# A change to a kernel

A Trainium2 kernel in raw Bass. Each change is traced through the code before it is run; then its result is given, and at the end why.

## The inputs

From the reference program:

~~~python
kernel_name = 'mk_flamingo_gated_d1_seqx_r4_1e1a6c'
~~~

The reference program's inputs, by name, type and shape:

~~~text
x: float32 [8, 256, 512]
ctx_2048: float32 [8, 256, 512]
g_xattn: float32 [1]
g_ffn: float32 [1]
L0_xattn_theta_w: float32 [128, 256]
L0_xattn_theta_b: float32 [128]
L0_xattn_phi_w: float32 [128, 256]
L0_xattn_phi_b: float32 [128]
L0_xattn_g_w: float32 [128, 256]
L0_xattn_g_b: float32 [128]
L0_xattn_ln_gamma: float32 [128, 512]
L0_xattn_ln_beta: float32 [128, 512]
L0_xattn_out_w: float32 [256, 128]
L0_xattn_out_b: float32 [256]
L0_ffn_w1: float32 [2048, 512]
L0_ffn_w2: float32 [2048, 512]
L0_ffn_w3: float32 [512, 2048]
~~~

## The kernel

This version passes the check below. Parts that the changes do not touch are left out, as marked.

~~~python
from contextlib import ExitStack
import concourse.bass as bass
from concourse import mybir
F32 = mybir.dt.float32
BF16 = mybir.dt.bfloat16
ALU = mybir.AluOpType
ACT = mybir.ActivationFunctionType
AX_X = mybir.AxisListType.X
P = 128
ROUND = 1.5 * 2.0 ** 23
LN_EPS = 1e-5
RMS_EPS = 1e-6
QUANT_EPS = 1e-5
QMAX = 127.0
def wait_apart(eng, sem, value, passed):
    eng.wait_ge(sem, value)
    eng.sem_inc(passed, 1)
class Tally:
    def __init__(self, sem):
        self.sem, self.n, self.moved = sem, 0, 0
    def inc(self, ins):
        ins.then_inc(self.sem, 1)
        self.n += 1
    def value(self):
        return self.moved + self.n
    def wait(self, eng):
        eng.wait_ge(self.sem, self.value())
    def enter(self, turns, per_turn):
        self.moved, self.start, self.per_turn = turns * per_turn, self.n, per_turn
    def leave(self, total_turns):
        assert self.n - self.start == self.per_turn, (self.n, self.start, self.per_turn)
        self.moved = 0
        self.n = self.start + self.per_turn * total_turns
def gated_cross_attention_bitffn(nc, x, ctx_in, gates_in, biases_in, theta_wt, phi_wt, g_wt, gamma, beta, out_wt, w1t, w2t, w3t,
                                 out):
    B, D, T = x.shape
    L = theta_wt.shape[1]
    FF = w1t.shape[1]
    DH = D // P
    TC = T // P
    NT = B * DH
    KI = T // P
    KF = FF // P
    FC = FF // 512
    WCOLS = KI * FF
    WCH = WCOLS // 4
    WAB = WCOLS // 8
# ... lines 48 to 53 left out
    with ExitStack() as ctx:
        def sb(name, shape, dt=F32):
            return ctx.enter_context(nc.sbuf_tensor(name, shape, dt))
        def ps(name, shape, dt=F32):
            return ctx.enter_context(nc.psum_tensor(name, shape, dt))
        def sem(name):
            return ctx.enter_context(nc.semaphore(name))
# ... lines 61 to 69 left out
        prob = sb("prob", [P, TC, T])
# ... lines 71 to 83 left out
        ident = sb("ident", [P, P])
# ... lines 85 to 103 left out
        wmean = sb("wmean", [P, 3])
# ... lines 105 to 111 left out
        hsc = sb("hsc", [P, 8])
        dq = sb("dq", [P, 2])
        S1 = WCOLS
        h_sb = [stage[:, k * FF:(k + 1) * FF] for k in range(2)]
        hT_sb = stage[:, 2 * FF:2 * FF + FF // 2].bitcast(BF16)
        hq = stage[:, 3 * FF:3 * FF + FF // 2].bitcast(BF16)
# ... lines 118 to 123 left out
        banks = [ps(f"bank{n}", [P, 512]) for n in range(8)]
        b_th, b_ph, b_gt = banks[0], banks[1], banks[2]
        b_sc = [banks[0], banks[1], banks[3], banks[4]]
        b_pt = banks[5:7]
        b_at = [banks[3], banks[4]]
        b_st = banks[7]
        b_u1 = [banks[0], banks[2]]
        b_u2 = [banks[1], banks[3]]
        b_hT = [banks[4], banks[5]]
        b_dn = banks[6]
        b_xT = banks[7]
        (consts_loaded, ident_made, gates_ready, xvar_ready, xrstd_ready, xn_ready, xc_made, proj_done, th_ready,
# ... lines 136 to 147 left out
        small_loaded, proj_w_loaded = sem("small_loaded"), sem("proj_w_loaded")
# ... lines 149 to 155 left out
        dve_chain, pool_chain = sem("dve_chain"), sem("pool_chain")
        s12_ready = sem("s12_ready")
        xnm_ready = sem("xnm_ready")
        waits_passed = sem("waits_passed")
        NSMALL, NPROJ, NCONST = 2, 3, 3
        block = ctx.enter_context(nc.Block())
        @block.sync
        def _(sp):
# ... lines 164 to 206 left out
        def _(pool):
# ... lines 208 to 217 left out
            def inv_root(dst, src, ready, n, done):
                pool.wait_ge(ready, n)
                nc.gpsimd.tensor_tensor(dst, src, neghalf[:, 0:src.shape[1]], ALU.pow).then_inc(done, 1)
            def residual(b, s, turn):
                pool.wait_ge(x_loaded[s], 16 * turn)
                pool.wait_ge(c_loaded[s], 16 * turn)
                for o in range(DH):
                    if not (isinstance(b, int) and b == 0 and o == 0):
                        wait_apart(pool, xc_made, 2 * b + o, waits_passed)
                    nc.gpsimd.tensor_scalar(xtmp[:, :], c_sb[:, s, o], biases[:, 3 + o:4 + o], tg[:, 0:1], ALU.add, ALU.mult)\
                        .then_inc(pool_chain, 1)
                    link.n += 1
                    link.wait(pool)
                    nc.gpsimd.tensor_tensor(x2[:, bass.ds((2 * b + o) * T, T)], xtmp[:, :], x_sb[:, s, o], ALU.add)\
                        .then_inc(xc_made, 1)
            def weight_round(k, chunks):
                for c in chunks:
                    if c == 0:
                        wait_apart(pool, winv_ready, k + 1, waits_passed)
                    src = stage[:, (k % 2) * WCOLS + c * WCH:(k % 2) * WCOLS + (c + 1) * WCH]
                    nc.gpsimd.tensor_scalar(src, src, winv[:, 0:1], ROUND, ALU.mult, ALU.add).then_inc(wround_done, 1)
            def x_norm(b, s):
                for o in range(DH):
                    nc.gpsimd.tensor_scalar(xn[:, o], x_sb[:, s, o], xnm[:, o:o + 1], xrs[:, o:o + 1],
                                            ALU.add, ALU.mult).then_inc(xn_ready, 1)
            def tx_root(i):
                inv_root(tsc[:, 5:6], tsc[:, 4:5], txvar_ready, i + 1, txrstd_ready)
            def normalise(i, chunks):
                if chunks[0] == 0:
                    wait_apart(pool, rsum_ready, i + 1, waits_passed)
                for c in chunks:
                    nc.gpsimd.tensor_scalar(prob[:, c], prob[:, c], rsum[:, c:c + 1], 1.0, ALU.mult, ALU.mult)\
                        .then_inc(pnorm_ready, 1)
            def step(i, s, turn, before=True, weight=None):
                inv_root(xrs[:, :], xve[:, :], xvar_ready, i + 2, xrstd_ready)
                if weight is not None:
                    weight_round(weight, (0, 1))
                pool.wait_ge(xrstd_ready, i + 2)
                wait_apart(pool, proj_done, 3 * i + 3, waits_passed)
                x_norm(i + 1, 1 - s)
                if weight is not None:
                    weight_round(weight, (2, 3))
                residual(i + 1, 1 - s, turn + s)
                normalise(i, (0, 1))
                if before:
                    tx_root(i - 1)
                normalise(i, (2, 3))
            pool.wait_ge(small_loaded, 16 * NSMALL)
            inv_root(xrs[:, :], xve[:, :], xvar_ready, 1, xrstd_ready)
            pool.wait_ge(xrstd_ready, 1)
            x_norm(0, 0)
            pool.wait_ge(gates_ready, 1)
            residual(0, 0, 1)
            step(0, 0, 1, before=False)
# ... lines 272 to 276 left out
            def prep_quant(u):
                wait_apart(pool, fqs_ready, u + 1, waits_passed)
                for k in range(2):
                    nc.gpsimd.tensor_scalar(y_sb[:, k], y_sb[:, k], fsc[:, 11, k:k + 1], ROUND, ALU.mult, ALU.add)\
                        .then_inc(pool_chain, 1)
                    link.n += 1
                if not (isinstance(u, int) and u == 0):
                    wait_apart(pool, xt_done, u, waits_passed)
                wait_apart(pool, pool_chain, link.value(), waits_passed)
                nc.gpsimd.tensor_scalar(xq, y_sb.rearrange("p k t -> p (k t)"), -ROUND, 1.0, ALU.add, ALU.mult)\
                    .then_inc(xq_ready, 1)
            def root_h(t):
                inv_root(hsc[:, 3:4], hsc[:, 2:3], hms_ready, t + 1, hr_ready)
            def hidden_quant(t, k):
                if not (isinstance(t, int) and t == 0):
                    wait_apart(pool, hT_done, 2 * t, waits_passed)
                wait_apart(pool, qs_ready, t + 1, waits_passed)
                for half in range(2):
                    part = h_sb[k][:, half * FF // 2:(half + 1) * FF // 2]
                    nc.gpsimd.tensor_scalar(part, part, hsc[:, 5:6], ROUND, ALU.mult, ALU.add).then_inc(pool_chain, 1)
                    link.n += 1
                for half in range(2):
                    if half == 0:
                        wait_apart(pool, pool_chain, link.value() - 1, waits_passed)
                    else:
                        wait_apart(pool, pool_chain, link.value(), waits_passed)
                    nc.gpsimd.tensor_scalar(hq[:, half * FF // 2:(half + 1) * FF // 2],
                                            h_sb[k][:, half * FF // 2:(half + 1) * FF // 2], -ROUND, 1.0,
                                            ALU.add, ALU.mult).then_inc(hq_ready, 1)
            def pair(u, last=False):
                if not last:
# ... lines 308 to 313 left out
                if not last:
                    prep_quant(u + 1)
                root_h(2 * u + 1)
                hidden_quant(2 * u + 1, 1)
            def prep_root(u):
                inv_root(fsc[:, 1], fsc[:, 0], fvar_ready, 2 * u + 2, frstd_ready)
            def prep_root_square(u):
                inv_root(fsc[:, 3], fsc[:, 2], fms_ready, u + 1, fr_ready)
# ... lines 322 to 336 left out
        def _(act):
            for dst, src in ((theta_w, theta_wt), (phi_w, phi_wt), (g_w, g_wt)):
                act.dma_start(dst[:, :, :], src.rearrange("(h p) l -> p h l", p=P)).then_inc(proj_w_loaded, 16)
            act.dma_start(biases[:, :], biases_in).then_inc(small_loaded, 16)
            act.dma_start(gates[:, :], gates_in.rearrange("(a n) -> a n", a=1).to_broadcast([P, 2]))\
                .then_inc(small_loaded, 16)
            act.wait_ge(small_loaded, 16 * NSMALL)
            nc.scalar.activation(tg[:, :], gates[:, :], ACT.Tanh).then_inc(gates_ready, 1)
            def weight_abs(k, c):
                if c % 2 == 0:
                    act.wait_ge(w_loaded[c // 2], 16 * (k + 1))
                if c == 0:
                    if not (isinstance(k, int) and k == 0):
                        wait_apart(act, wpart_ready, k, waits_passed)
                src = stage[:, bass.ds((k % 2) * WCOLS + c * WAB, WAB)]
                nc.scalar.activation(wq[:, bass.ds(k * WCOLS + c * WAB, WAB)], src, ACT.Abs,
# ... lines 353 to 359 left out
            def evac_x(u, bank=b_xT):
                act.wait_ge(xt_done, u + 1)
                nc.scalar.copy(xT, bank[:, :].bitcast(BF16)).then_inc(xT_ready, 1)
            def relu(i):
                act.wait_ge(hn_ready, i + 1)
                nc.scalar.activation(z[:, :], hn[:, :], ACT.Relu).then_inc(z_ready, 1)
# ... lines 366 to 371 left out
            def step(i, s, before=True, older=True, weight=None):
                half = 4 * (1 - s)
                def piece(n):
                    if weight is not None:
                        weight_abs(weight, half + n)
                act.wait_ge(proj_done, 3 * i + 1)
                nc.scalar.activation(th[:, :], b_th[:, :], ACT.Identity, bias=biases[:, 0:1]).then_inc(th_ready, 1)
                piece(0)
                act.wait_ge(proj_done, 3 * i + 2)
                nc.scalar.activation(ph[:, :], b_ph[:, :], ACT.Identity, bias=biases[:, 1:2]).then_inc(ph_ready, 1)
                if older:
                    relu(i - 2)
                piece(1)
                act.wait_ge(proj_done, 3 * i + 3)
                nc.scalar.copy(gs[:, s], b_gt[:, :]).then_inc(g_ready, 1)
                piece(2)
                if i_is_last(i):
                    center(0, 0)
                    center(0, 1)
                if before:
                    evac_p(i - 1)
                if i_is_last(i):
                    evac_x(0, banks[5])
                piece(3)
                for c in range(TC):
                    if c == 0 and not (isinstance(i, int) and i == 0):
                        act.wait_ge(rsum_ready, i)
                    act.wait_ge(smax_ready, 4 * i + c + 1)
                    nc.scalar.activation(prob[:, c], b_sc[c][:, :], ACT.Exp, bias=nmax[:, c:c + 1],
                                         accum_out=esum[:, c:c + 1]).then_inc(exp_done, 1)
# ... lines 402 to 408 left out
            def silu(t, k, c, u):
                if c == 0 and k == 0:
                    act.wait_ge(s12_ready, 2 * u + 2)
                act.wait_ge(up1_done, 4 * t + c + 1)
                bank = b_u1[0 if isinstance(t, int) and t == 0 else c % 2]
                nc.scalar.activation(sil[:, c % 2], bank[:, :], ACT.Silu, scale=s12[:, 0, k:k + 1])\
                    .then_inc(sil_done, 1)
            def square(t, k, c):
                act.wait_ge(hm_done, 4 * t + c + 1)
                if c == 0 and not (isinstance(t, int) and t == 0):
                    act.wait_ge(hms_ready, t)
                if c > 0:
                    act.wait_ge(sq_done, 4 * t + c)
                nc.scalar.activation(junk, h_sb[k][:, c * 512:(c + 1) * 512], ACT.Square,
                                     accum_out=ssq[:, c:c + 1]).then_inc(sq_done, 1)
            def evac_h(t):
                for half, ready in enumerate((hTa_ready, hTb_ready)):
                    act.wait_ge(hT_done, 2 * t + 1 + half)
                    nc.scalar.copy(hT_sb[:, half * FF // 2:(half + 1) * FF // 2], b_hT[half][:, :].bitcast(BF16))\
                        .then_inc(ready, 1)
            def tile(t, k, u, before=True, prep=True):
                silu(t, k, 0, u)
                silu(t, k, 1, u)
                square(t, k, 0)
                silu(t, k, 2, u)
                square(t, k, 1)
                if before:
                    evac_h(t - 1)
                silu(t, k, 3, u)
                square(t, k, 2)
                square(t, k, 3)
                if k == 0 and prep:
                    center(u + 1, 0)
                    center(u + 1, 1)
                if k == 1 and prep:
                    evac_x(u + 1)
            silu(0, 0, 0, 0)
            relu(B - 2)
            silu(0, 0, 1, 0)
            square(0, 0, 0)
            evac_p(B - 1)
            square(0, 0, 1)
            silu(0, 0, 2, 0)
            square(0, 0, 2)
            silu(0, 0, 3, 0)
# ... lines 454 to 465 left out
        def _(dve):
            link = Tally(dve_chain)
            V = nc.vector
            def x_stats(b, s, turn):
                dve.wait_ge(x_loaded[s], 16 * turn)
                for o in range(DH):
                    link.inc(V.bn_stats(xst[:, o], x_sb[:, s, o]))
                wait_apart(dve, dve_chain, link.value(), waits_passed)
                for o in range(DH):
                    link.inc(V.bn_aggr(xmv[:, o], xst[:, o]))
                link.wait(dve)
                if not (isinstance(b, int) and b == 0):
                    dve.wait_ge(xn_ready, 2 * b)
                V.tensor_scalar(xnm[:, :], xmv[:, :, 0], -1.0, None, ALU.mult).then_inc(xnm_ready, 1)
                V.tensor_scalar(xve[:, :], xmv[:, :, 1], LN_EPS, None, ALU.add).then_inc(xvar_ready, 1)
            def row_max(i, c):
                dve.wait_ge(sc_done, 4 * i + c + 1)
                V.tensor_reduce(nmax[:, c:c + 1], b_sc[c][:, :], AX_X, ALU.max, negate=True)\
                    .then_inc(smax_ready, 1)
# ... lines 485 to 490 left out
            def weight_clip(k, c):
                dve.wait_ge(wround_done, 4 * k + c + 1)
                dst = wq[:, bass.ds(k * WCOLS + c * WCH, WCH)]
                src = stage[:, bass.ds((k % 2) * WCOLS + c * WCH, WCH)]
                link.inc(V.tensor_scalar(dst, src, ROUND, 1.0, ALU.subtract, ALU.min))
                link.wait(dve)
                V.tensor_scalar(dst, dst, -1.0, None, ALU.max).then_inc(wq_done, 1)
            def weight_part(k):
                dve.wait_ge(wabs_done, 8 * k + 8)
                V.tensor_reduce(wpart[:, :], wsum[:, :], AX_X, ALU.add).then_inc(wpart_ready, 1)
            def tx_var(i):
                dve.wait_ge(var_done, i + 1)
                V.tensor_scalar(tsc[:, 4:5], b_st[:, 1:2], LN_EPS, None, ALU.add).then_inc(txvar_ready, 1)
            def tx_norm(i):
                dve.wait_ge(txrstd_ready, i + 1)
                dve.wait_ge(gam_done, i + 1)
                V.scalar_tensor_tensor(hn[:, :], hn[:, :], tsc[:, 5:6], bet[:, :], ALU.mult, ALU.add)\
                    .then_inc(hn_ready, 1)
            def add_out(i):
                for o in range(DH):
                    dve.wait_ge(out_done, 2 * i + o + 1)
                    dve.wait_ge(xc_made, 2 * i + o + 1)
                    at = x2[:, bass.ds((2 * i + o) * T, T)]
                    V.scalar_tensor_tensor(at, b_at[o][:, :], tg[:, 0:1], at, ALU.mult, ALU.add).then_inc(x2_ready, 1)
            def tx_mean(i):
                dve.wait_ge(tx_done, i + 1)
                link.inc(V.bn_stats(tst[:, :], b_gt[:, :]))
                wait_apart(dve, dve_chain, link.value(), waits_passed)
                link.inc(V.bn_aggr(tmv[:, :], tst[:, :]))
                link.wait(dve)
                V.tensor_tensor(tsc[:, 0:1], tmv[:, 0:1], biases[:, 2:3], ALU.add).then_inc(lmean_ready, 1)
            def tx_dev(i):
                dve.wait_ge(mu_done, i + 1)
                link.inc(V.tensor_tensor(tsc[:, 1:2], biases[:, 2:3], b_st[:, 0:1], ALU.subtract))
                link.wait(dve)
                link.inc(V.tensor_tensor(tsc[:, 2:3], tmv[:, 0:1], tsc[:, 1:2], ALU.add))
                link.wait(dve)
                V.scalar_tensor_tensor(tsc[:, 3:4], tsc[:, 2:3], tsc[:, 2:3], tmv[:, 1:2], ALU.mult, ALU.add)\
                    .then_inc(dev_ready, 1)
            def tx_gamma(i):
                if not (isinstance(i, int) and i == 0):
                    dve.wait_ge(z_ready, i)
                V.scalar_tensor_tensor(hn[:, :], b_gt[:, :], tsc[:, 1:2], gam[:, :], ALU.add, ALU.mult)\
                    .then_inc(gam_done, 1)
            def sum_inverse(i):
                dve.wait_ge(exp_done, 4 * i + 4)
                V.reciprocal(rsum[:, :], esum[:, :]).then_inc(rsum_ready, 1)
            def step(i, s, turn, before=True, older=True, weight=None):
                if weight is not None and s == 1:
                    weight_part(weight)
                if older:
                    tx_var(i - 2)
                x_stats(i + 1, 1 - s, turn + s)
                if older:
                    tx_norm(i - 2)
                if weight is not None and s == 1:
                    weight_scale(weight)
                if older:
                    add_out(i - 2)
                if weight is not None:
                    for c in ((2, 3), (0, 1))[s]:
                        weight_clip(weight, c)
                if before:
                    tx_mean(i - 1)
                row_max(i, 0)
                row_max(i, 1)
                if before:
                    tx_dev(i - 1)
                row_max(i, 2)
                row_max(i, 3)
                if before:
                    tx_gamma(i - 1)
                sum_inverse(i)
            x_stats(0, 0, 1)
            step(0, 0, 1, before=False, older=False)
            dve.wait_ge(gates_ready, 1)
# ... lines 567 to 569 left out
            PER = 4 * 2 + 4 * 2 + 1 + 4
# ... lines 571 to 573 left out
                step(2 * j, 0, j + 1, weight=j - 2)
                link.leave(B // 2 - 2)
            def fix_factors():
                link.inc(V.tensor_scalar(fk[:, :], wmean[:, :], 1.0 / QMAX, None, ALU.mult))
                link.wait(dve)
                link.inc(V.tensor_scalar(fk[:, 2:3], fk[:, 2:3], tg[:, 1:2], None, ALU.mult))
                link.wait(dve)
            def x2_tile(t):
                return x2[:, bass.ds(t * T, T)]
            def row_stats(u, k):
                link.inc(V.bn_stats(fst[:, k], x2_tile(2 * u + k)))
            def prep_mean(u):
                wait_apart(dve, dve_chain, link.value(), waits_passed)
                for k in range(2):
                    link.inc(V.bn_aggr(fmv[:, k], fst[:, k]))
                link.wait(dve)
                V.tensor_scalar(fsc[:, 12], fmv[:, :, 0], -1.0, None, ALU.mult).then_inc(fvar_ready, 1)
                V.tensor_scalar(fsc[:, 0], fmv[:, :, 1], LN_EPS, None, ALU.add).then_inc(fvar_ready, 1)
            def prep_square(u):
                dve.wait_ge(frstd_ready, u + 1)
                link.inc(V.tensor_tensor(fsc[:, 4], fmv[:, :, 1], fsc[:, 1], ALU.mult))
                link.wait(dve)
                link.inc(V.tensor_tensor(fsc[:, 5], fsc[:, 4], fsc[:, 1], ALU.mult))
                link.wait(dve)
                V.tensor_scalar(fsc[:, 2], fsc[:, 5], RMS_EPS, None, ALU.add).then_inc(fms_ready, 1)
            def prep_max(u, k):
                dve.wait_ge(y_ready, 2 * u + 1 + k)
                link.inc(V.tensor_reduce(fsc[:, 6, k:k + 1], y_sb[:, k], AX_X, ALU.max, apply_absolute_value=True))
            def prep_scale(u, n):
                if n == 0:
                    dve.wait_ge(fr_ready, u + 1)
                else:
                    link.wait(dve)
                if n == 0:
                    link.inc(V.tensor_tensor(fsc[:, 7], fsc[:, 1], fsc[:, 3], ALU.mult))
                elif n == 1:
                    link.inc(V.tensor_tensor(fsc[:, 8], fsc[:, 6], fsc[:, 7], ALU.mult))
                elif n == 2:
                    link.inc(V.tensor_scalar(fsc[:, 9], fsc[:, 8], QUANT_EPS, None, ALU.max))
                elif n == 3:
                    link.inc(V.reciprocal(fsc[:, 10], fsc[:, 9]))
                else:
                    V.scalar_tensor_tensor(fsc[:, 11], fsc[:, 10], QMAX, fsc[:, 7], ALU.mult, ALU.mult)\
                        .then_inc(fqs_ready, 1)
            def set_scales(u):
                V.tensor_scalar(s12[:, 0], fsc[:, 9], fk[:, 0:1], None, ALU.mult).then_inc(s12_ready, 1)
                V.tensor_scalar(s12[:, 1], fsc[:, 9], fk[:, 1:2], None, ALU.mult).then_inc(s12_ready, 1)
                dve.wait_ge(s12_ready, 2 * u + 2)
            def hmul(t, k, c):
                dve.wait_ge(up2_done, 4 * t + c + 1)
                dve.wait_ge(sil_done, 4 * t + c + 1)
                if c == 0 and not (isinstance(t, int) and t < 2):
                    dve.wait_ge(hq_ready, 2 * (t - 1))
                bank = b_u2[0 if isinstance(t, int) and t == 0 else c % 2]
                V.scalar_tensor_tensor(h_sb[k][:, c * 512:(c + 1) * 512], bank[:, :], s12[:, 1, k:k + 1],
                                       sil[:, c % 2], ALU.mult, ALU.mult).then_inc(hm_done, 1)
            def absmax(t, k, c):
                dve.wait_ge(hm_done, 4 * t + c + 1)
                link.inc(V.tensor_reduce(m4[:, c:c + 1], h_sb[k][:, c * 512:(c + 1) * 512], AX_X, ALU.max,
                                         apply_absolute_value=True))
            def mean_square(t):
                dve.wait_ge(sq_done, 4 * t + 4)
                link.inc(V.tensor_reduce(hsc[:, 1:2], ssq[:, :], AX_X, ALU.add))
                link.wait(dve)
                V.tensor_scalar(hsc[:, 2:3], hsc[:, 1:2], 1.0 / FF, RMS_EPS, ALU.mult, ALU.add).then_inc(hms_ready, 1)
            def hidden_scale(t, k):
                link.inc(V.tensor_reduce(hsc[:, 0:1], m4[:, :], AX_X, ALU.max))
                mean_square(t)
                dve.wait_ge(hr_ready, t + 1)
                link.inc(V.tensor_scalar(hsc[:, 4:5], hsc[:, 0:1], hsc[:, 3:4], QUANT_EPS, ALU.mult, ALU.max))
                link.wait(dve)
                link.inc(V.reciprocal(hsc[:, 6:7], hsc[:, 4:5]))
                link.wait(dve)
                V.scalar_tensor_tensor(hsc[:, 5:6], hsc[:, 6:7], QMAX, hsc[:, 3:4], ALU.mult, ALU.mult)\
                    .then_inc(qs_ready, 1)
                link.inc(V.tensor_scalar(dq[:, k:k + 1], hsc[:, 4:5], fk[:, 2:3], None, ALU.mult))
                link.wait(dve)
            def down(t, k, u):
                dve.wait_ge(dn_done, t + 1)
                dve.wait_ge(xo_free[k], 16 * (u + 1))
                V.scalar_tensor_tensor(xo[:, k], b_dn[:, :], dq[:, k:k + 1], x2_tile(t), ALU.mult, ALU.add)\
                    .then_inc(xo_ready, 1)
            def tile(t, k, u, down_before=True, prep=True):
                even, odd = k == 0 and prep, k == 1 and prep
                hmul(t, k, 0)
                if odd:
                    prep_max(u + 1, 1)
                if even:
                    row_stats(u + 1, 0)
                hmul(t, k, 1)
                if even:
                    row_stats(u + 1, 1)
                if odd:
                    prep_scale(u + 1, 0)
                absmax(t, k, 0)
                if odd:
                    prep_scale(u + 1, 1)
                hmul(t, k, 2)
                if even:
                    prep_mean(u + 1)
                if odd:
                    prep_scale(u + 1, 2)
                absmax(t, k, 1)
                if odd:
                    prep_scale(u + 1, 3)
                if down_before:
                    down(t - 2, k, u - 1)
                if odd:
                    prep_scale(u + 1, 4)
                hmul(t, k, 3)
                if even:
                    prep_square(u + 1)
                absmax(t, k, 2)
                absmax(t, k, 3)
                link.wait(dve)
                hidden_scale(t, k)
                if odd:
                    set_scales(u + 1)
                if even:
                    prep_max(u + 1, 0)
            weight_part(B // 2 - 2)
            row_stats(0, 0)
            row_stats(0, 1)
            prep_mean(0)
            tx_var(B - 3)
            tx_norm(B - 3)
            prep_square(0)
            weight_scale(B // 2 - 2)
            add_out(B - 3)
            prep_max(0, 0)
            prep_max(0, 1)
            for n in range(5):
                prep_scale(0, n)
            weight_clip(B // 2 - 2, 0)
            weight_clip(B // 2 - 2, 1)
            fix_factors()
            set_scales(0)
            tx_mean(B - 2)
            row_max(B - 1, 0)
            row_max(B - 1, 1)
# ... lines 714 to 716 left out
            tx_gamma(B - 2)
            tx_var(B - 2)
            sum_inverse(B - 1)
            hmul(0, 0, 0)
            tx_norm(B - 2)
            absmax(0, 0, 0)
            add_out(B - 2)
            hmul(0, 0, 1)
            weight_clip(B // 2 - 2, 2)
            absmax(0, 0, 1)
            weight_clip(B // 2 - 2, 3)
            row_stats(1, 0)
            row_stats(1, 1)
            prep_mean(1)
            tx_mean(B - 1)
            hmul(0, 0, 2)
            tx_dev(B - 1)
            tx_gamma(B - 1)
            tx_var(B - 1)
            absmax(0, 0, 2)
            tx_norm(B - 1)
            hmul(0, 0, 3)
            prep_square(1)
            absmax(0, 0, 3)
            add_out(B - 1)
            link.wait(dve)
            hidden_scale(0, 0)
            prep_max(1, 0)
            tile(1, 1, 0, down_before=False)
            FPER = 2 * (4 + 5) + 4 + 2 + 2 + 4
            with dve.Fori(1, NT // 2 - 1) as u:
# ... lines 748 to 750 left out
                link.leave(NT // 2 - 2)
            tile(NT - 2, 0, NT // 2 - 1, prep=False)
            tile(NT - 1, 1, NT // 2 - 1, prep=False)
            down(NT - 2, 0, NT // 2 - 1)
            down(NT - 1, 1, NT // 2 - 1)
        @block.tensor
        def _(pe):
            mm, tr = nc.tensor.matmul, nc.tensor.transpose
            def static_zero(i):
                return isinstance(i, int) and i == 0
            def project(i, s, turn, older):
                if static_zero(i):
                    pe.wait_ge(proj_w_loaded, 16 * NPROJ)
                pe.wait_ge(c_loaded[s], 16 * turn)
                if not static_zero(i):
                    pe.wait_ge(exp_done, 4 * i - 3)
                for h in range(DH):
                    last = mm(b_th[:, :], theta_w[:, h], c_sb[:, s, h], start=h == 0, stop=h == DH - 1)
                last.then_inc(proj_done, 1)
                if older:
                    var_mm(i - 2)
                if not static_zero(i):
                    pe.wait_ge(exp_done, 4 * i - 2)
                pe.wait_ge(xn_ready, 2 * i + 2)
                for h in range(DH):
                    last = mm(b_ph[:, :], phi_w[:, h], xn[:, h], start=h == 0, stop=h == DH - 1)
                last.then_inc(proj_done, 1)
                if isinstance(i, int) and i == 1:
                    pe.wait_ge(g_ready, 1)
                elif not static_zero(i):
                    pe.wait_ge(gam_done, i - 1)
                for c in range(TC):
                    for h in range(DH):
                        last = mm(b_gt[:, c * P:(c + 1) * P], xn[:, h, c * P:(c + 1) * P], g_w[:, h],
                                  start=h == 0, stop=h == DH - 1)
                last.then_inc(proj_done, 1)
            def out_proj(i, last=False):
                if static_zero(i):
                    pe.wait_ge(consts_loaded, 16 * NCONST)
                if last:
                    pe.wait_ge(x2_ready, 2 * i)
                else:
                    pe.wait_ge(exp_done, 4 * i + 8)
                pe.wait_ge(z_ready, i + 1)
                for o in range(DH):
                    mm(b_at[o][:, :], out_w[:, o * P:(o + 1) * P], z[:, :], start=True, stop=True).then_inc(out_done, 1)
            def values(i, s, last=False):
                if static_zero(i):
                    pe.wait_ge(ident_made, 7)
                pe.wait_ge(pnorm_ready, 4 * i + 4)
                def contract(c):
                    pe.wait_ge(pT_ready, 4 * i + c + 1)
                    if c == 0 and not last:
                        pe.wait_ge(g_ready, i + 2)
                    return mm(b_gt[:, :], gs[:, s, c * P:(c + 1) * P], probT[:, c], start=c == 0, stop=c == TC - 1)
                for c in range(TC):
                    if c >= 2 or not static_zero(i):
                        pe.wait_ge(pT_ready, 4 * i + c - 1)
                    for tc in range(TC):
                        last = tr(b_pt[c % 2][:, tc * P:(tc + 1) * P], prob[:, tc, c * P:(c + 1) * P], ident[:, :])
                    last.then_inc(pT_done, 1)
                    if c >= 1:
                        contract(c - 1)
                contract(TC - 1).then_inc(tx_done, 1)
            def mean_mm(i):
                pe.wait_ge(lmean_ready, i + 1)
                if not static_zero(i):
                    pe.wait_ge(txvar_ready, i)
                mm(b_st[:, 0:1], avg[:, :], tsc[:, 0:1], start=True, stop=True).then_inc(mu_done, 1)
            def var_mm(i):
                pe.wait_ge(dev_ready, i + 1)
                mm(b_st[:, 1:2], avg[:, :], tsc[:, 3:4], start=True, stop=True).then_inc(var_done, 1)
            def turn_x(u, bank=b_xT):
                pe.wait_ge(xq_ready, u + 1)
                if static_zero(u):
                    pe.wait_ge(pT_ready, 4 * (B - 2) + 3)
                for n in range(2 * KI):
                    last = tr(bank[:, :].bitcast(BF16)[:, n * P:(n + 1) * P], xq[:, n * P:(n + 1) * P], identb[:, :])
                last.then_inc(xt_done, 1)
            def step(i, s, turn, before=True, older=True, weight=None):
                project(i, s, turn, older)
                if weight is not None and s == 1:
                    pe.wait_ge(wpart_ready, weight + 1)
                    pe.wait_ge(txvar_ready, i - 1)
                    mm(b_st[:, 4:5], avg[:, :], wpart[:, :], start=True, stop=True).then_inc(wtot_done, 1)
                if older:
                    out_proj(i - 2)
                if before:
                    values(i - 1, 1 - s)
                if isinstance(i, int) and i == B - 1:
                    turn_x(0, b_pt[0])
                for c in range(TC):
                    if c == 0:
                        pe.wait_ge(th_ready, i + 1)
                        pe.wait_ge(ph_ready, i + 1)
                    if c >= 2 and older:
                        pe.wait_ge(x2_ready, 2 * i + c - 5)
                    elif c >= 2 and before:
                        pe.wait_ge(exp_done, 4 * i + c - 3)
                    mm(b_sc[c][:, :], th[:, c * P:(c + 1) * P], ph[:, :], start=True, stop=True)\
                        .then_inc(sc_done, 1)
                    if c == 2 and before:
                        if weight is not None and s == 1:
                            pe.wait_ge(winv_ready, weight + 1)
                        mean_mm(i - 1)
            step(0, 0, 1, before=False, older=False)
            step(1, 1, 1, older=False)
            with pe.Fori(1, B // 2 - 1) as j:
                step(2 * j, 0, j + 1, weight=j - 1)
# ... lines 860 to 862 left out
            def up(t, k, c):
                first = static_zero(t)
                if first and c == 0:
                    pe.wait_ge(exp_done, 4 * B - 2)
                    pe.wait_ge(xT_ready, 1)
                    pe.wait_ge(wq_done, 8)
                elif first:
                    pe.wait_ge(hm_done, c)
                elif isinstance(t, int) and t == 1 and c == 0:
                    pe.wait_ge(hm_done, 4)
                elif isinstance(t, int) and t == 1 and c == 1:
                    pe.wait_ge(x2_ready, NT)
                    pe.wait_ge(gam_done, B)
                else:
                    pe.wait_ge(hm_done, 4 * t + c - 1)
                n = 0 if first else c % 2
                for w, (bank, done) in enumerate(((b_u1[n], up1_done), (b_u2[n], up2_done))):
                    for q in range(KI):
                        at = w * WCOLS + q * FF + c * 512
                        last = mm(bank[:, :], xT[:, (k * KI + q) * P:(k * KI + q + 1) * P], wq[:, at:at + 512],
                                  start=q == 0, stop=q == KI - 1)
                    last.then_inc(done, 1)
            def turn_h(t):
                for half in range(2):
                    pe.wait_ge(hq_ready, 2 * t + half + 1)
                    if not static_zero(t):
                        pe.wait_ge((hTa_ready, hTb_ready)[half], t)
                    for n in range(KF // 2):
                        at = (half * KF // 2 + n) * P
                        last = tr(b_hT[half][:, :].bitcast(BF16)[:, n * P:(n + 1) * P], hq[:, at:at + P], identb[:, :])
                    last.then_inc(hT_done, 1)
            def down(t, turn=None):
                if not static_zero(t):
                    pe.wait_ge(xo_ready, t)
                else:
                    pe.wait_ge(wq_done, 12)
                for q in range(KF):
                    if q == KF // 2 and turn is not None:
                        turn_x(turn)
                    if q % (KF // 2) == 0:
                        pe.wait_ge((hTa_ready, hTb_ready)[q // (KF // 2)], t + 1)
                    at = 2 * WCOLS + q * T
                    last = mm(b_dn[:, :], hT_sb[:, q * P:(q + 1) * P], wq[:, at:at + T], start=q == 0, stop=q == KF - 1)
                last.then_inc(dn_done, 1)
            def tile(t, k, u, before=True, prep=True):
                if k == 0:
                    pe.wait_ge(xT_ready, u + 1)
                for c in range(FC):
                    if c == 3 and before:
                        turn_h(t - 1)
                    up(t, k, c)
                if before:
                    down(t - 1, u + 1 if k == 1 and prep else None)
            var_mm(B - 2)
            up(0, 0, 0)
            out_proj(B - 2)
            up(0, 0, 1)
            pe.wait_ge(xT_ready, 1)
            values(B - 1, 1, last=True)
            up(0, 0, 2)
            mean_mm(B - 1)
            var_mm(B - 1)
            up(0, 0, 3)
            out_proj(B - 1, last=True)
            tile(1, 1, 0)
            with pe.Fori(1, NT // 2 - 1) as u:
                tile(2 * u, 0, u)
# ... lines 930 to 934 left out
def kernel(**inputs):
# ... lines 936 to 953 left out
    args = [nc.dram_tensor(f"{name}_dram", a.shape, mybir.dt.from_np(a.dtype), kind="ExternalInput").ap()
            for name, a in arrays.items()]
    out = nc.dram_tensor("out_dram", arrays["x"].shape, F32, kind="ExternalOutput").ap()
# ... lines 957 to 960 left out
~~~

## The check

Each version is built for the chip and then run in the instruction-level simulator with its race detector on. The run must end, and the outputs must be finite and agree with the reference within bounds. A version can fail by a data race, a semaphore race, a deadlock, NaN or inf, wrong values, a read of memory that it has not written, or a refusal by the build. The simulator fills memory that was never written with NaN and refuses most reads of bytes that still belong to an earlier tile.

## Change 1, to the kernel above

~~~diff
--- before.py
+++ after.py
@@ -129,6 +129,7 @@
         b_st = banks[7]
         b_u1 = [banks[0], banks[2]]
         b_u2 = [banks[1], banks[3]]
+        b_first = [(banks[0], banks[1]), (banks[0], banks[1]), (banks[5], banks[6]), (banks[0], banks[1])]
         b_hT = [banks[4], banks[5]]
         b_dn = banks[6]
         b_xT = banks[7]
@@ -157,6 +158,7 @@
         s12_ready = sem("s12_ready")
         xnm_ready = sem("xnm_ready")
         waits_passed = sem("waits_passed")
+        last_hq_ready = sem("last_hq_ready")
         NSMALL, NPROJ, NCONST = 2, 3, 3
         block = ctx.enter_context(nc.Block())
         @block.sync
@@ -257,12 +259,14 @@
                 x_norm(i + 1, 1 - s)
                 if weight is not None:
                     weight_round(weight, (2, 3))
-                residual(i + 1, 1 - s, turn + s)
+                if before:
+                    residual(i + 1, 1 - s, turn + s)
                 normalise(i, (0, 1))
                 if before:
                     tx_root(i - 1)
                 normalise(i, (2, 3))
-            pool.wait_ge(small_loaded, 16 * NSMALL)
+                if not before:
+                    residual(i + 1, 1 - s, turn + s)
             inv_root(xrs[:, :], xve[:, :], xvar_ready, 1, xrstd_ready)
             pool.wait_ge(xrstd_ready, 1)
             x_norm(0, 0)
@@ -287,21 +291,16 @@
                     .then_inc(xq_ready, 1)
             def root_h(t):
                 inv_root(hsc[:, 3:4], hsc[:, 2:3], hms_ready, t + 1, hr_ready)
-            def hidden_quant(t, k):
+            def hidden_quant(t, k, last=False):
                 if not (isinstance(t, int) and t == 0):
                     wait_apart(pool, hT_done, 2 * t, waits_passed)
                 wait_apart(pool, qs_ready, t + 1, waits_passed)
-                for half in range(2):
+                for half in range(2 if not last else 1):
                     part = h_sb[k][:, half * FF // 2:(half + 1) * FF // 2]
                     nc.gpsimd.tensor_scalar(part, part, hsc[:, 5:6], ROUND, ALU.mult, ALU.add).then_inc(pool_chain, 1)
                     link.n += 1
-                for half in range(2):
-                    if half == 0:
-                        wait_apart(pool, pool_chain, link.value() - 1, waits_passed)
-                    else:
-                        wait_apart(pool, pool_chain, link.value(), waits_passed)
-                    nc.gpsimd.tensor_scalar(hq[:, half * FF // 2:(half + 1) * FF // 2],
-                                            h_sb[k][:, half * FF // 2:(half + 1) * FF // 2], -ROUND, 1.0,
+                    wait_apart(pool, pool_chain, link.value(), waits_passed)
+                    nc.gpsimd.tensor_scalar(hq[:, half * FF // 2:(half + 1) * FF // 2], part, -ROUND, 1.0,
                                             ALU.add, ALU.mult).then_inc(hq_ready, 1)
             def pair(u, last=False):
                 if not last:
@@ -314,7 +313,7 @@
                 if not last:
                     prep_quant(u + 1)
                 root_h(2 * u + 1)
-                hidden_quant(2 * u + 1, 1)
+                hidden_quant(2 * u + 1, 1, last)
             def prep_root(u):
                 inv_root(fsc[:, 1], fsc[:, 0], fvar_ready, 2 * u + 2, frstd_ready)
             def prep_root_square(u):
@@ -410,7 +409,7 @@
                 if c == 0 and k == 0:
                     act.wait_ge(s12_ready, 2 * u + 2)
                 act.wait_ge(up1_done, 4 * t + c + 1)
-                bank = b_u1[0 if isinstance(t, int) and t == 0 else c % 2]
+                bank = b_first[c][0] if isinstance(t, int) and t == 0 else b_u1[c % 2]
                 nc.scalar.activation(sil[:, c % 2], bank[:, :], ACT.Silu, scale=s12[:, 0, k:k + 1])\
                     .then_inc(sil_done, 1)
             def square(t, k, c):
@@ -442,11 +441,11 @@
                     center(u + 1, 1)
                 if k == 1 and prep:
                     evac_x(u + 1)
+            relu(B - 2)
             silu(0, 0, 0, 0)
-            relu(B - 2)
-            silu(0, 0, 1, 0)
             square(0, 0, 0)
             evac_p(B - 1)
+            silu(0, 0, 1, 0)
             square(0, 0, 1)
             silu(0, 0, 2, 0)
             square(0, 0, 2)
@@ -538,8 +537,6 @@
             def step(i, s, turn, before=True, older=True, weight=None):
                 if weight is not None and s == 1:
                     weight_part(weight)
-                if older:
-                    tx_var(i - 2)
                 x_stats(i + 1, 1 - s, turn + s)
                 if older:
                     tx_norm(i - 2)
@@ -560,6 +557,7 @@
                 row_max(i, 3)
                 if before:
                     tx_gamma(i - 1)
+                    tx_var(i - 1)
                 sum_inverse(i)
             x_stats(0, 0, 1)
             step(0, 0, 1, before=False, older=False)
@@ -574,6 +572,7 @@
                 step(2 * j, 0, j + 1, weight=j - 2)
                 link.leave(B // 2 - 2)
             def fix_factors():
+                dve.wait_ge(winv_ready, 3)
                 link.inc(V.tensor_scalar(fk[:, :], wmean[:, :], 1.0 / QMAX, None, ALU.mult))
                 link.wait(dve)
                 link.inc(V.tensor_scalar(fk[:, 2:3], fk[:, 2:3], tg[:, 1:2], None, ALU.mult))
@@ -624,7 +623,7 @@
                 dve.wait_ge(sil_done, 4 * t + c + 1)
                 if c == 0 and not (isinstance(t, int) and t < 2):
                     dve.wait_ge(hq_ready, 2 * (t - 1))
-                bank = b_u2[0 if isinstance(t, int) and t == 0 else c % 2]
+                bank = b_first[c][1] if isinstance(t, int) and t == 0 else b_u2[c % 2]
                 V.scalar_tensor_tensor(h_sb[k][:, c * 512:(c + 1) * 512], bank[:, :], s12[:, 1, k:k + 1],
                                        sil[:, c % 2], ALU.mult, ALU.mult).then_inc(hm_done, 1)
             def absmax(t, k, c):
@@ -664,22 +663,19 @@
                 if even:
                     row_stats(u + 1, 1)
                 if odd:
-                    prep_scale(u + 1, 0)
+                    prep_scale(u + 1, 1)
                 absmax(t, k, 0)
                 if odd:
-                    prep_scale(u + 1, 1)
+                    prep_scale(u + 1, 2)
+                    prep_scale(u + 1, 3)
                 hmul(t, k, 2)
+                if odd:
+                    prep_scale(u + 1, 4)
                 if even:
                     prep_mean(u + 1)
-                if odd:
-                    prep_scale(u + 1, 2)
-                absmax(t, k, 1)
-                if odd:
-                    prep_scale(u + 1, 3)
                 if down_before:
                     down(t - 2, k, u - 1)
-                if odd:
-                    prep_scale(u + 1, 4)
+                absmax(t, k, 1)
                 hmul(t, k, 3)
                 if even:
                     prep_square(u + 1)
@@ -690,24 +686,23 @@
                 if odd:
                     set_scales(u + 1)
                 if even:
+                    prep_scale(u + 1, 0)
                     prep_max(u + 1, 0)
             weight_part(B // 2 - 2)
             row_stats(0, 0)
             row_stats(0, 1)
             prep_mean(0)
-            tx_var(B - 3)
             tx_norm(B - 3)
             prep_square(0)
             weight_scale(B // 2 - 2)
             add_out(B - 3)
+            fix_factors()
             prep_max(0, 0)
             prep_max(0, 1)
             for n in range(5):
                 prep_scale(0, n)
+            set_scales(0)
             weight_clip(B // 2 - 2, 0)
-            weight_clip(B // 2 - 2, 1)
-            fix_factors()
-            set_scales(0)
             tx_mean(B - 2)
             row_max(B - 1, 0)
             row_max(B - 1, 1)
@@ -717,30 +712,32 @@
             tx_gamma(B - 2)
             tx_var(B - 2)
             sum_inverse(B - 1)
+            tx_norm(B - 2)
+            weight_clip(B // 2 - 2, 1)
             hmul(0, 0, 0)
-            tx_norm(B - 2)
             absmax(0, 0, 0)
             add_out(B - 2)
-            hmul(0, 0, 1)
-            weight_clip(B // 2 - 2, 2)
-            absmax(0, 0, 1)
-            weight_clip(B // 2 - 2, 3)
             row_stats(1, 0)
             row_stats(1, 1)
             prep_mean(1)
+            weight_clip(B // 2 - 2, 2)
+            weight_clip(B // 2 - 2, 3)
             tx_mean(B - 1)
-            hmul(0, 0, 2)
+            hmul(0, 0, 1)
             tx_dev(B - 1)
             tx_gamma(B - 1)
+            absmax(0, 0, 1)
             tx_var(B - 1)
+            hmul(0, 0, 2)
+            tx_norm(B - 1)
             absmax(0, 0, 2)
-            tx_norm(B - 1)
             hmul(0, 0, 3)
             prep_square(1)
             absmax(0, 0, 3)
             add_out(B - 1)
             link.wait(dve)
             hidden_scale(0, 0)
+            prep_scale(1, 0)
             prep_max(1, 0)
             tile(1, 1, 0, down_before=False)
             FPER = 2 * (4 + 5) + 4 + 2 + 2 + 4
@@ -751,6 +748,11 @@
                 link.leave(NT // 2 - 2)
             tile(NT - 2, 0, NT // 2 - 1, prep=False)
             tile(NT - 1, 1, NT // 2 - 1, prep=False)
+            last_half = h_sb[1][:, FF // 2:]
+            link.inc(V.tensor_scalar(last_half, last_half, hsc[:, 5:6], ROUND, ALU.mult, ALU.add))
+            link.wait(dve)
+            dve.wait_ge(hT_done, 2 * NT - 2)
+            V.tensor_scalar(hq[:, FF // 2:], last_half, -ROUND, 1.0, ALU.add, ALU.mult).then_inc(last_hq_ready, 1)
             down(NT - 2, 0, NT // 2 - 1)
             down(NT - 1, 1, NT // 2 - 1)
         @block.tensor
@@ -758,7 +760,7 @@
             mm, tr = nc.tensor.matmul, nc.tensor.transpose
             def static_zero(i):
                 return isinstance(i, int) and i == 0
-            def project(i, s, turn, older):
+            def project(i, s, turn):
                 if static_zero(i):
                     pe.wait_ge(proj_w_loaded, 16 * NPROJ)
                 pe.wait_ge(c_loaded[s], 16 * turn)
@@ -767,8 +769,6 @@
                 for h in range(DH):
                     last = mm(b_th[:, :], theta_w[:, h], c_sb[:, s, h], start=h == 0, stop=h == DH - 1)
                 last.then_inc(proj_done, 1)
-                if older:
-                    var_mm(i - 2)
                 if not static_zero(i):
                     pe.wait_ge(exp_done, 4 * i - 2)
                 pe.wait_ge(xn_ready, 2 * i + 2)
@@ -784,17 +784,17 @@
                         last = mm(b_gt[:, c * P:(c + 1) * P], xn[:, h, c * P:(c + 1) * P], g_w[:, h],
                                   start=h == 0, stop=h == DH - 1)
                 last.then_inc(proj_done, 1)
-            def out_proj(i, last=False):
-                if static_zero(i):
+            def out_proj(i, halves, last=False):
+                if static_zero(i) and halves[0] == 0:
                     pe.wait_ge(consts_loaded, 16 * NCONST)
-                if last:
+                if last and halves[0] == 0:
                     pe.wait_ge(x2_ready, 2 * i)
-                else:
+                elif halves[0] == 0:
                     pe.wait_ge(exp_done, 4 * i + 8)
                 pe.wait_ge(z_ready, i + 1)
-                for o in range(DH):
+                for o in halves:
                     mm(b_at[o][:, :], out_w[:, o * P:(o + 1) * P], z[:, :], start=True, stop=True).then_inc(out_done, 1)
-            def values(i, s, last=False):
+            def values(i, s, out_half=None, last=False):
                 if static_zero(i):
                     pe.wait_ge(ident_made, 7)
                 pe.wait_ge(pnorm_ready, 4 * i + 4)
@@ -807,8 +807,10 @@
                     if c >= 2 or not static_zero(i):
                         pe.wait_ge(pT_ready, 4 * i + c - 1)
                     for tc in range(TC):
-                        last = tr(b_pt[c % 2][:, tc * P:(tc + 1) * P], prob[:, tc, c * P:(c + 1) * P], ident[:, :])
-                    last.then_inc(pT_done, 1)
+                        last_tr = tr(b_pt[c % 2][:, tc * P:(tc + 1) * P], prob[:, tc, c * P:(c + 1) * P], ident[:, :])
+                    last_tr.then_inc(pT_done, 1)
+                    if c == 0 and out_half is not None:
+                        out_half(i - 1, (1,))
                     if c >= 1:
                         contract(c - 1)
                 contract(TC - 1).then_inc(tx_done, 1)
@@ -828,15 +830,15 @@
                     last = tr(bank[:, :].bitcast(BF16)[:, n * P:(n + 1) * P], xq[:, n * P:(n + 1) * P], identb[:, :])
                 last.then_inc(xt_done, 1)
             def step(i, s, turn, before=True, older=True, weight=None):
-                project(i, s, turn, older)
+                project(i, s, turn)
                 if weight is not None and s == 1:
                     pe.wait_ge(wpart_ready, weight + 1)
                     pe.wait_ge(txvar_ready, i - 1)
                     mm(b_st[:, 4:5], avg[:, :], wpart[:, :], start=True, stop=True).then_inc(wtot_done, 1)
                 if older:
-                    out_proj(i - 2)
+                    out_proj(i - 2, (0,))
                 if before:
-                    values(i - 1, 1 - s)
+                    values(i - 1, 1 - s, out_proj if older else None)
                 if isinstance(i, int) and i == B - 1:
                     turn_x(0, b_pt[0])
                 for c in range(TC):
@@ -853,6 +855,8 @@
                         if weight is not None and s == 1:
                             pe.wait_ge(winv_ready, weight + 1)
                         mean_mm(i - 1)
+                if before:
+                    var_mm(i - 1)
             step(0, 0, 1, before=False, older=False)
             step(1, 1, 1, older=False)
             with pe.Fori(1, B // 2 - 1) as j:
@@ -866,8 +870,10 @@
                     pe.wait_ge(exp_done, 4 * B - 2)
                     pe.wait_ge(xT_ready, 1)
                     pe.wait_ge(wq_done, 8)
+                elif first and c == 2:
+                    pe.wait_ge(pT_ready, 4 * B)
                 elif first:
-                    pe.wait_ge(hm_done, c)
+                    pe.wait_ge(hm_done, (c + 1) // 2)
                 elif isinstance(t, int) and t == 1 and c == 0:
                     pe.wait_ge(hm_done, 4)
                 elif isinstance(t, int) and t == 1 and c == 1:
@@ -875,8 +881,8 @@
                     pe.wait_ge(gam_done, B)
                 else:
                     pe.wait_ge(hm_done, 4 * t + c - 1)
-                n = 0 if first else c % 2
-                for w, (bank, done) in enumerate(((b_u1[n], up1_done), (b_u2[n], up2_done))):
+                pair = b_first[c] if first else (b_u1[c % 2], b_u2[c % 2])
+                for w, (bank, done) in enumerate(zip(pair, (up1_done, up2_done))):
                     for q in range(KI):
                         at = w * WCOLS + q * FF + c * 512
                         last = mm(bank[:, :], xT[:, (k * KI + q) * P:(k * KI + q + 1) * P], wq[:, at:at + 512],
@@ -884,7 +890,10 @@
                     last.then_inc(done, 1)
             def turn_h(t):
                 for half in range(2):
-                    pe.wait_ge(hq_ready, 2 * t + half + 1)
+                    if isinstance(t, int) and t == NT - 1 and half == 1:
+                        pe.wait_ge(last_hq_ready, 1)
+                    else:
+                        pe.wait_ge(hq_ready, 2 * t + half + 1)
                     if not static_zero(t):
                         pe.wait_ge((hTa_ready, hTb_ready)[half], t)
                     for n in range(KF // 2):
@@ -913,17 +922,16 @@
                     up(t, k, c)
                 if before:
                     down(t - 1, u + 1 if k == 1 and prep else None)
-            var_mm(B - 2)
             up(0, 0, 0)
-            out_proj(B - 2)
+            out_proj(B - 2, (0,))
+            pe.wait_ge(xT_ready, 1)
+            values(B - 1, 1, out_proj, last=True)
             up(0, 0, 1)
-            pe.wait_ge(xT_ready, 1)
-            values(B - 1, 1, last=True)
+            mean_mm(B - 1)
             up(0, 0, 2)
-            mean_mm(B - 1)
             var_mm(B - 1)
             up(0, 0, 3)
-            out_proj(B - 1, last=True)
+            out_proj(B - 1, (0, 1), last=True)
             tile(1, 1, 0)
             with pe.Fori(1, NT // 2 - 1) as u:
                 tile(2 * u, 0, u)
~~~

### Trace

1. Hunks in order.
- `b_first`: bank pairs for tile 0, with (5,6) at c=2. New semaphore `last_hq_ready`.
- Pool `step`: `residual` follows `normalise` when `before=False`. The `small_loaded` wait goes.
- Pool `hidden_quant`: round and subtract per half. The last tile does half 0 only.
- ACT: bank for tile 0, and the order of `relu(B - 2)`, `silu`, `square`, `evac_p`.
- DVE: `tx_var(i - 1)` now stands near the end of the step, before `sum_inverse(i)`. `fix_factors` waits `winv_ready` 3. The scale steps, prologue and last half change.
- PE: `var_mm` ends the step, `out_proj` is split, `values` keeps `last`, and `up` has new waits and banks.

2. Does Pool still see loaded biases? `residual` reads `biases` and `tg`. `pool.wait_ge(gates_ready, 1)` stands before `residual(0, 0, 1)`, and ACT raises it after `act.wait_ge(small_loaded, 16 * NSMALL)`, both small loads. `x_norm(0, 0)` reads only `x_sb`, `xnm`, `xrs`. That wait closes it.

3. `residual(1, 1, 1)` now follows `normalise(0, ...)`. That needs `rsum_ready` 1 from DVE step 0, which needs no residual of batch 1. `xc_made` still rises in the order 1, 2, 3, 4. The body of load_batch is left out, but the printed side shows no cycle.

4. `hidden_quant`, t=0: Pool increments the chain, waits `link.value()`, writes hq half 0, then repeats. Two chain increments per call remain, so the loop tally holds. `hq` is overwritten only after `hT_done` 2t, all of turn_h(t-1).

5. Last tile. Pool gives one `hq_ready`, total 2NT-1. PE half 0 waits 2(NT-1)+1 = 2NT-1, and half 1 waits `last_hq_ready` 1. DVE's half is h_sb[1] columns FF/2 onward, disjoint from Pool's half. ACT's squares of it are done (`sq_done` 4t+4 in `mean_square`), and the absmax reads are in the chain. `hsc[:, 5:6]` raises `qs_ready`, not the chain. Is it visible to DVE? The later `dq` instruction is chained and waited. The Trainium skill's VectorE page says a semaphore or one intervening DVE op removes the stale read, and the PSUM page calls the VectorE queue strict FIFO, so the `dq` wait covers it. The second write waits `link.wait(dve)` and `hT_done` 2NT-2, which is turn_h(NT-2) finished. That transpose is issued in PE tile NT-1 before up c=3, so there is no cycle with `down(NT - 2)`. All operands are SBUF tensors or a [P,1] scalar, legal on VectorE.

6. `var_mm` count: steps 1 to B-1 give 0 to B-2, then `var_mm(B - 1)`. `tx_var`: steps 1 to B-2 give 0 to B-3, then B-2 and B-1 explicitly. In step i PE issues mean_mm(i-1), score c=3, then var_mm(i-1), which waits `dev_ready` i. DVE does tx_dev after row_max c=1, then row_max 2 and 3, tx_gamma, tx_var. No later DVE item is needed by var_mm. Bank 7: mean_mm(i-1) waits `txvar_ready` i-1, and the wtot matmul waits `txvar_ready` i-1, so DVE's read of column 1 is over. `tsc[:, 4:5]` is overwritten after tx_norm(i-2) waited `txrstd_ready` i-1, hence after Pool's read.

7. Split `out_proj`. Half 1 of i-2 runs inside values(i-1) after the c=0 transposes. Its bank 4 was freed by the `exp_done` 4i wait taken with half 0. Does DVE deadlock? Step i `add_out(i-2)` o=1 needs `pnorm_ready` 4i, from Pool step i-1. That needs rsum_ready i, and `tx_root(i-2)` needs txvar_ready i-1, both at the end of DVE step i-1. No cycle. Score c=3 waits x2_ready 2i-2, both halves read.
Does z get overwritten early? relu(i-2) waits hn_ready i-1, and DVE issues that tx_norm after add_out(i-3) waited both out_done counts. Closed by `dve.wait_ge(out_done, 2 * i + o + 1)`.

8. In `values`, `last` was rebound to an instruction, so the g_ready wait was skipped. It now runs as g_ready i+2. In step i that is g_ready i+1 for values(i-1), and ACT copies it before evac_p(i-1). For B-1 `last=True` survives, so the impossible count B+1 is not waited.

9. Epilogue on PE: up0, out_proj half 0, values(B-1) with half 1, up1, mean_mm, up2, var_mm, up3, out_proj(B-1).
- ACT: relu(B-2) needs hn_ready B-1, and DVE issues tx_norm(B-2) before hmul0. silu0, square0 (hm_done 1), evac_p serve values, and silu1 comes after. This matches.
- DVE: hmul0, add_out(B-2) (half 1 after the c=0 transposes), tx_mean(B-1), hmul1, tx_dev (mean_mm follows up1), tx_gamma, tx_var (var_mm follows up2, which waits no hm_done beyond 1), hmul2. No cycle.

10. Banks in tile 0. up1 reuses 0,1 after hm_done 1, and up3 after hm_done 2. up2 writes 5,6 after `pT_ready` 4B, so every transpose there is evacuated. Turn_x's bank 5 was read before xT_ready 1, waited ahead of values(B-1). sil slot 0 at silu2: PE passed hm_done 1 before up1, so hmul0 has read it. Slot 1 at silu3: up3 waited hm_done 2. Turn_h(0) writes 4,5 and down(0) writes 6, after up(1,1,0) waited hm_done 4; bank 4 is covered by x2_ready NT before up(1,1,1).

11. Stage aliasing, with FF=2048 from four chunks of 512. h_sb[0] is weight chunk 0, h_sb[1] chunk 1, hT in chunk 2, hq in chunk 3. Clip 0 and clip 1 precede hmul0. Clips 2 and 3 precede hidden_scale(0, 0), which raises qs_ready 1 for Pool's hq write; evac_h(0) follows that. up0 needs wq_done 8 only, and down(0) needs 12.

12. `fix_factors` after weight_scale(2): three weights give winv_ready 3, matching PE's weight+1. weight_scale is left out, so the place of the wmean write is not visible. The wait can only strengthen the order. set_scales(0) has fk and fsc[9] behind chain waits.

13. prep_scale n=0 moves to the even tile, one link either way: 18+4+2+2+4 = 30 per pair. It waits fr_ready u+2, and prep_square(u+1) was issued earlier in that tile. n=1 waits the chain, covering prep_max of both halves. fsc[7]'s older readers are on DVE, earlier, and covered by the `s12_ready` wait of `set_scales` and the chain waits since. The middle of Pool's `pair` is left out, but Pool's waits there rest on work DVE issues earlier.

14. The Pool epilogue order is left out. DVE now needs normalise(B-1) complete before add_out(B-2) o=1 passes. Anything Pool would await before that is likely rsum and txvar, both already issued. This is the residual risk.

15. No fault was found. The riskiest access is up(0,0,2) on banks 5 and 6, closed by `pe.wait_ge(pT_ready, 4 * B)`. The other is DVE's write to hq's second half, closed by `dve.wait_ge(hT_done, 2 * NT - 2)`. The forecast is a pass, with a small chance of deadlock in unseen Pool order.

Verdict before the run: it passes the check (chance of passing: 84 in 100).

### Result

The version passed the check.

## Why change 1 passed

A near version failed with a data race:

~~~text
RaceCondition: Single-core race (core 0)
READ(wmean) without proper synchronization with prior op WRITE(wmean) which is DVE instruction #183, but this READ is only synchronized with DVE instructions through #182.
Prior Instruction I-1567 : DVE TensorCopy wait:S[dve_chain]>=73 out=[dt.float32@wmean_set+2:[[3, 128], [1, 1]]] in=[dt.float32@wmt_set:[[1, 128], [1, 1]]] 
[cut]
~~~

From that version to this one:

~~~diff
--- before.py
+++ after.py
@@ -573,4 +573,5 @@
                 link.leave(B // 2 - 2)
             def fix_factors():
+                dve.wait_ge(winv_ready, 3)
                 link.inc(V.tensor_scalar(fk[:, :], wmean[:, :], 1.0 / QMAX, None, ALU.mult))
                 link.wait(dve)
~~~

The easiest place to break is `fix_factors()`, which reads `wmean`. The change moves it up to just behind `weight_scale(B // 2 - 2)` and `add_out(B - 3)`.

In the passing kernel it stood after `weight_clip(B // 2 - 2, 0)`, which waits `wround_done` 9 for k=2. Pool raises that only after `wait_apart(pool, winv_ready, k + 1, waits_passed)`, so DVE was indirectly ordered behind `winv_ready` 3. The move drops that path.

The added `dve.wait_ge(winv_ready, 3)` restores it directly. The near version differs by this line alone. Its message names a DVE TensorCopy, #183, writing `wmean` at offset 2, and a read of `wmean` synchronized only through #182. The reader is likely the first `tensor_scalar` of `fix_factors`. A DVE instruction behind the copy likely raises `winv_ready`; its line is left out, but the pass with the wait supports this.

The deciding rule comes from the message: DVE program order does not synchronize a DVE read with an earlier DVE write. The VectorE page agrees that DRAIN does not make a same-engine read-after-write safe. It also measures one intervening DVE op as enough, and `add_out` puts two there, so a stale read on the chip is not shown (chip not run).

The trace in hindsight. The forecast was right. Step 12 decided it, but only partly: it matched `winv_ready` 3 to the third weight, then said "The wait can only strengthen the order". That is true, yet it missed that the move had removed the order through `weight_clip` and `wround_done` and through the chain waits of `prep_scale`, so a wait or an explicit drain is necessary. Step 15 accordingly named other accesses as riskiest. Step 12 rested on the left-out `weight_scale`, step 3 on the body of `load_batch`, which is not printed, steps 13 and 14 on left-out Pool lines, and step 14 guessed with "likely rsum and txvar". The pass settles, for the simulator, the doubt about deadlock in the unseen Pool order.

To carry over. When a DVE read is moved ahead of waits on other engines' work, check whether one of those waits indirectly ordered it behind an earlier DVE write, and whether a direct semaphore wait now does so.
